# A change to a kernel

A Trainium2 kernel in raw Bass. Each change is traced through the code before it is run; then its result is given, and at the end why.

## The inputs

From the reference program:

~~~python
kernel_name = 'mk_adaln_attn_ffn_d1_seqx_r4_13d50c'
~~~

The reference program's inputs, by name, type and shape:

~~~text
x: float32 [2, 1024, 256]
cond_1024: float32 [2, 256]
mask_SxS_bk0: bool [1024, 1024]
L0_cond_score_w: float32 [256, 1]
L0_cond_score_b: float32 [1]
L0_attn_rms_w: float32 [256]
L0_attn_in_proj: float32 [256, 1024]
L0_attn_conv_w: float32 [512, 4]
L0_attn_conv_b: float32 [512]
L0_attn_x_proj: float32 [512, 48]
L0_attn_dt_w: float32 [16, 512]
L0_attn_dt_b: float32 [512]
L0_attn_A_log: float32 [512, 16]
L0_attn_D: float32 [512]
L0_attn_out_proj: float32 [512, 256]
L0_cond2_Wq: float32 [256, 256]
L0_cond2_Wk: float32 [256, 256]
L0_cond2_Wv: float32 [256, 256]
L0_cond2_Wt: float32 [256, 256]
L0_cond2_Wo: float32 [256, 256]
L0_ffn_w1_w: float32 [1024, 256]
L0_ffn_w1_s: float32 [1024]
L0_ffn_w2_w: float32 [1024, 256]
L0_ffn_w2_s: float32 [1024]
L0_ffn_h1_w: float32 [1024, 1024]
L0_ffn_h1_s: float32 [1024]
L0_ffn_h2_w: float32 [1024, 1024]
L0_ffn_h2_s: float32 [1024]
L0_ffn_w3_w: float32 [256, 1024]
L0_ffn_w3_s: float32 [256]
~~~

## The kernel

This version passes the check below. Parts that the changes do not touch are left out, as marked.

~~~python
import numpy as np
import concourse.bass as bass
from concourse import mybir
from concourse.alu_op_type import AluOpType as ALU
from contextlib import ExitStack
F32 = mybir.dt.float32
U8 = mybir.dt.uint8
I32 = mybir.dt.int32
ACT = mybir.ActivationFunctionType
AX = mybir.AxisListType
P = 128
B, S, DM = 2, 1024, 256
DI, NS, DR, KC = 512, 16, 16, 4
NH, HE = 16, 16
HID = 1024
KD = DM // P
CT = DI // P
T = 512
NT = T // P
HALVES = S // T
NCH = B * HALVES
NG = B * S // P
GB = S // P
KH = HID // P
QR = 32
# ... lines 26 to 32 stand in the diff
_at = 0
for _name, _n in (("rms_w", KD), ("conv_w", CT * KC), ("conv_b", CT), ("A_log", CT * NS), ("D", CT),
                  ("score_w", KD), ("cond", KD * B), ("score_b", 1), ("dt_one", 1), ("w1_s", KH), ("w2_s", KH), ("h1_s", KH),
                  ("h2_s", KH), ("w3_s", KD)):
    VEC[_name] = (_at, _at + _n)
    _at += _n
NVEC = _at
BROWS = 2
BSLOTS = 3
RING = 4
PIECES = NS // BROWS
PROLOGUE = {3: [("T", 0), ("T", 1)], 4: [("I", 0)], 5: [("I", 1)], 6: [("V", 0)], 8: [("V", 1)], 9: [("I", 2)], 10: [("I", 3)], 12: [("V", 2)],
            14: [("V", 3)], 16: [("X", 0)], 19: [("XT", 0), ("D", 0)], 20: [("D", 1)], 21: [("D", 2)], 22: [("D", 3)],
# ... lines 46 to 72 left out
def all_slots():
    head = [("T", 0, k) for k in range(KD)] + [("F", 0, 0)] + [("I", 0, m) for m in EARLY_I] + [("V", 0, m) for m in range(HEAD_CONV, CT)]
    head += [("X", 0, 0)] + [("D", 0, m) for m in range(CT)] + [("XT", 0, 0)]
    beside = [[] for _ in range(2 * NCH * NS)]
    for c in range(NCH):
        at = 2 * c * NS
# ... lines 79 to 83 left out
        else:
            for h, jobs in epilogue_slots(c - 1).items():
                beside[at + h] += jobs
        if c + 1 < NCH:
            for h, jobs in prologue_slots(c + 1).items():
                beside[at + h] += jobs
# ... lines 90 to 98 left out
    last = NCH - 1
# ... lines 100 to 106 left out
BATCH_STEPS = [f"{x}{i}" for i in range(GB // 2) for x in ("turn_x", "turn_x_out")]
# ... lines 108 to 121 left out
def turned(n, i):
    return NT * n + (LAST_TURNED if n == NCH * NS - 1 else TURNED).index(i) + 1
# ... lines 124 to 135 left out
        ("S", 1, 0): 3, ("MT", 1, 0): 2, ("W12", 0, 0): 3, ("WT", 0, 0): 3, ("H", 1, 0): 3, ("HT", 1, 0): 1,
        ("H", 2, 0): 3, ("HT", 2, 0): 1}
WARM_ZEROS = 8
WARM_HEAD = {"mag": 2, "V": 2, "X": 3}
def build(nc, x, w_in, w_out, w_x, w_dt, wq, wqT, wk, wvT, wtT, woT, w_outT, f1, f2, fh1, fh2, f3, mask, w1_s, w2_s, h1_s, h2_s, w3_s, vecs, consts, out):
    ctx = ExitStack()
    with ctx:
        def sb(name, shape, dt=F32):
            return ctx.enter_context(nc.sbuf_tensor(name, shape, dt))
        def sem(name):
            return ctx.enter_context(nc.semaphore(name))
        xt = sb("xt", [P, NG, DM])
        x1T = sb("x1T", [P, KD, S])
# ... lines 149 to 155 stand in the diff
        diag = sb("diag", [P, CT * KC * P])
        diagD = sb("diagD", [P, CT, P])
        xr = sb("xr", [P, CT * (T + KC - 1)])
        par = [sb(f"par{i}", [P, 4, CT * T]) for i in range(2)]
        scanmem = sb("scanmem", [P, BSLOTS * BROWS * T + RING * CT * T])
# ... lines 161 to 167 stand in the diff
        ss = sb("ss", [P, NG])
        cnt = sb("cnt", [P, NG])
        keep = sb("keep", [P, NG])
        keep1 = sb("keep1", [P, NG])
        scl = sb("scl", [P, NG])
        lnv = sb("lnv", [P, NG])
        fr = sb("fr", [P, 3, B])
        eps = sb("eps", [P, 1])
        half_b = sb("half_b", [P, CT])
        half_w = sb("half_w", [P, CT * KC])
        zero = sb("zero", [P, CT, KC - 1])
        tpD = sb("tpD", [P, KD, B, NH])
        u = sb("u", [P, KD, B * NH])
        a_sb = sb("a_sb", [P, GB, QR])
        wou = sb("wou", [P, CT, QR])
        g_sb = sb("g_sb", [P, KD, NH])
        qD = sb("qD", [P, KD, NH])
        r_sb = sb("r_sb", [P, KD, QR])
# ... lines 186 to 188 left out
        z_sb = sb("z_sb", [P, KD, QR])
# ... lines 190 to 197 left out
        ident = con[:, 0:P]
        bm = con[:, P:P + 2 * NH].rearrange("p (k h) -> p k h", k=KD)
        sel = con[:, P + 2 * NH:]
        sel_head, sel_w12, sel_h = sel[:, 0:NH], sel[:, P:P + 2 * NQ], sel[:, P + 2 * NQ:P + 2 * NQ + 2 * B]
        sel_batch = sel[:, P + 2 * NQ + 2 * B:]
        sel_same = sel[:, 0:P]
        a_x = wou[:, :, NH:QR]
        pT = a_sb
        def v(name):
            lo, hi = VEC[name]
            return vec[:, lo:hi]
        def xi(n):
            return par[n % 2][:, 0, :].rearrange("p (m t) -> p m t", m=CT)
# ... lines 211 to 216 left out
        def for_pool(n):
            room = xnT if n // NS == NCH - 1 else sm[:, :].rearrange("p (a t) -> p a t", t=T)
            return room[:, pool_sums(n) % 2, :]
        def scaling(n):
            return par[n % 2][:, 1, 0:NT * P].rearrange("p (i t) -> p i t", i=NT)
        win = wi[:, :].rearrange("p (k o) -> p k o", k=KD)
        Bb = scanmem[:, 0:BSLOTS * BROWS * T].rearrange("p (r t) -> p r t", t=T)
        hb = scanmem[:, BSLOTS * BROWS * T:].rearrange("p (r m t) -> p r m t", r=RING, m=CT)
# ... lines 225 to 253 left out
        last_slot = scanmem[:, BSLOTS * BROWS * T + (RING - 1) * CT * T:]
        scale_w12, scale_h1, scale_h2 = (last_slot[:, i * 512:(i + 1) * 512] for i in range(3))
        ff = last_slot[:, 3 * 512:3 * 512 + 2 * KH * QR].rearrange("p (a m q) -> p a m q", a=2, m=KH)
# ... lines 257 to 261 left out
        dA = ctx.enter_context(nc.psum_tensor("dA", [P, 2, T], F32))
        hT = ctx.enter_context(nc.psum_tensor("hT", [P, 2, DI], F32))
        yacc = ctx.enter_context(nc.psum_tensor("yacc", [P, 2, DI], F32))
        pp = ctx.enter_context(nc.psum_tensor("pp", [P, 2, 512], F32))
        brow = nc.dram_tensor("brow", [NCH, NS, T], F32, kind="Internal").ap()
        s_vec, s_w, s_aw, s_mrow, s_wout = sem("vec_in"), sem("w_in"), sem("aw_in"), sem("mrow_in"), sem("w_outT_in")
# ... lines 268 to 271 left out
        brow_out, out_done, gout_done = sem("brow_out"), sem("out_done"), sem("general_out_done")
# ... lines 273 to 326 left out
        def step(eng, b, name, i=None):
            if i is None:
                at = batch_base(b) + BATCH_STEPS.index(name)
                if at:
                    eng.wait_ge(chain, at)
# ... lines 332 to 337 left out
                ins.then_inc(self.s, 1)
                self.n += 1
                return self.n
            def after(self, n=None):
                self.eng.wait_ge(self.s, self.n if n is None else n)
        @block.sync
        def _(sp):
            def load_x(c):
                g = c * NT
                sp.dma_start(xt[:, g:g + NT, :], x[g * P:(g + NT) * P, :].rearrange("(g p) d -> p g d", p=P)).then_inc(s_x[c], 16)
            load_x(0)
            load_x(1)
            sp.dma_start(vec[:, :], vecs).then_inc(s_vec, 16)
# ... lines 351 to 357 stand in the diff
                sp.dma_start(aw[:, i, :, :], w.rearrange("(k p) o -> p k o", p=P)).then_inc(s_aw, 16)
            sp.dma_start(wt, wtT.rearrange("(k p) o -> p k o", p=P)).then_inc(s_aw, 16)
            sp.dma_start(wo[:, :, :], w_out.rearrange("(m p) o -> p m o", p=P)).then_inc(s_aw, 16)
            for q in range(NQ):
# ... lines 362 to 369 stand in the diff
                        sp.wait_ge(bx_ready, 2 * BROWS * (piece - BSLOTS + 1))
                    if piece == PIECES + BSLOTS:
                        sp.wait_ge(ranked, 3)
                        sp.dma_start(woutT, w_outT.rearrange("(k p) o -> p k o", p=P)).then_inc(s_wout, 16)
                    slot = piece % BSLOTS
                    src = brow[n:n + 1, j * BROWS:(j + 1) * BROWS, :].to_broadcast([P, BROWS, T])
                    sp.dma_start(Bb[:, slot * BROWS:(slot + 1) * BROWS, :], src).then_inc(bb_in[slot], 16)
            wait_full(sp, ("Z", NCH - 1, 3))
            sp.dma_start(W1, f1.rearrange("(k p) o -> p k o", p=P)).then_inc(s_ff1, 16)
            sp.dma_start(W2, f2.rearrange("(k p) o -> p k o", p=P)).then_inc(s_ff2, 16)
            sp.dma_start(W3, f3.rearrange("(k p) o -> p k o", p=P)).then_inc(s_ff3, 16)
            wait_full(sp, ("O", NCH - 2, 1))
            sp.dma_start(w3_row, w3_s.to_broadcast([P, DM])).then_inc(s_ff3, 16)
            sp.dma_start(H1, fh1.rearrange("(k p) o -> p k o", p=P)).then_inc(s_ffh1, 16)
            sp.wait_ge(hT_ready, NCH * NS * NT)
            for rows_, w in ((scale_w12[0:2 * QR, :], w1_s), (scale_w12[2 * QR:, :], w2_s)):
                for half in range(2):
                    sp.dma_start(rows_[half * QR:(half + 1) * QR, :], w[:, half * 512:(half + 1) * 512].to_broadcast([QR, 512])).then_inc(s_scales, 16)
            for rows_, w in ((scale_h1, h1_s), (scale_h2, h2_s)):
                for half in range(2):
                    sp.dma_start(rows_[half * 2 * QR:(half + 1) * 2 * QR, :], w[:, half * 512:(half + 1) * 512].to_broadcast([2 * QR, 512])).then_inc(s_scales, 16)
# ... lines 391 to 395 left out
            for g, tiles, made, count_ in ((0, 2, out_ready, 1), (2, 2, out_ready, 2), (NT, NT, out_ready, 3), (3 * NT, NT, pool_out_ready, 1), (2 * NT, NT, out_ready, 4)):
# ... lines 397 to 411 left out
        def _(pe):
            mm = nc.tensor.matmul
            def job_F(job, o):
                pe.wait_ge(s_vec, 32)
                for b in range(B):
                    for k in range(KD):
                        c0 = VEC["cond"][0] + k * B + b
                        last = mm(o[:, b:b + 1], vec[:, c0:c0 + 1].to_broadcast([P, P]), v("score_w")[:, k:k + 1], start=k == 0, stop=k == KD - 1)
                return last
            def job_TP(job, o):
                pe.wait_ge(s_aw, 16 * 7)
                cond = v("cond").rearrange("p (k b) -> p k b", k=KD)
                for m in range(KD):
                    for k in range(KD):
                        last = mm(o[:, m * B:(m + 1) * B], wt[:, k, m * P:(m + 1) * P], cond[:, k, :], start=k == 0, stop=k == KD - 1)
                return last
            def job_U(job, o):
                wait_read(pe, ("TP", 0, 0))
                for k in range(KD):
                    for m in range(KD):
                        last = mm(o[:, k * B * NH:(k + 1) * B * NH], aw[:, 0, m, k * P:(k + 1) * P], tpD[:, m, :, :], start=m == 0, stop=m == KD - 1)
                return last
            def job_T(job, o):
                _, n, k = job
                if n == 0:
# ... lines 437 to 439 left out
                    for i in range(NT):
                        last = nc.tensor.transpose(o[:, i * P:(i + 1) * P], xt[:, i, k * P:(k + 1) * P], ident)
                    return last
                pe.wait_ge(scaling_ready, NT * n)
                for i in range(NT):
                    last = mm(o[:, i * P:(i + 1) * P], xt[:, n * NT + i, k * P:(k + 1) * P], scaling(n)[:, i, :], start=True, stop=True)
                return last
            def in_proj(n, o, col):
                wait_read(pe, ("T", n, 1))
                for k in range(KD):
                    last = mm(o, win[:, k, col:col + P], xnT[:, k, :], start=k == 0, stop=k == KD - 1)
                return last
            def job_I(job, o):
                _, n, m = job
                if n == 0 and m == EARLY_I[0]:
                    wait_read(pe, ("T", n, 0))
                    pe.wait_ge(s_w, 48)
                return in_proj(n, o, m * P)
            def job_Z(job, o):
# ... lines 459 to 461 left out
                return in_proj(n, o, DI + m * P)
            def job_V(job, o):
                _, n, m = job
                if n:
                    pe.wait_ge(tap_ready, CT * (n - 1) + m + 1)
                    for k in range(KC - 1):
                        last = mm(o, dg[:, m, k, :], xr3[:, m, k:k + T], start=False, stop=k == KC - 2, skip_group_check=True)
                    return last
                wait_read(pe, ("I", n, m))
                pe.wait_ge(halo_ready, n + 1)
                if m == HEAD_CONV:
                    pe.wait_ge(diag_ready, CT * KC + CT)
                for k in range(KC):
                    last = mm(o, dg[:, m, k, :], xr3[:, m, k:k + T], start=k == 0, stop=k == KC - 1)
                return last
            def job_X(job, o):
                _, n, _ = job
                for m in range(CT):
                    if m in ended_by_vector(n):
                        wait_read(pe, ("V", n, m))
                    elif n:
# ... lines 483 to 501 stand in the diff
                return mm(o[:, m * P:(m + 1) * P], src, ident, start=False, stop=last, is_transpose=True, skip_group_check=True)
            def job_Y(job, o):
                _, e, i = job
                n = NS * (e + 1) - 1
                pe.wait_ge(mac_done, vector_sums(n, i))
                if i == 3 and by_pool(n):
                    pe.wait_ge(pool_sum_done, pool_sums(n))
                if e < NCH - 1:
                    for m in range(CT):
                        skip(o, e, i, m, m == 0)
                for m in range(CT):
                    last = add_turned(o, m, yTd[:, e % 2, i // 2, m * P:(m + 1) * P], True)
                return last
            def job_O(job, o):
# ... lines 516 to 518 left out
                for i in range(1 if e == NCH - 1 else 2):
# ... lines 520 to 525 left out
                    for m in range(CT):
                        last = mm(o[:, i * DM:(i + 1) * DM], dx(e)[:, m, t0:t0 + P], wo[:, m, :], start=m == 0, stop=m == CT - 1)
                return last
            def job_OU(job, o):
                pe.wait_ge(s_wout, 16)
                for m in range(CT):
                    for k in range(KD):
                        last = mm(o[:, m * NH:(m + 1) * NH], woutT[:, k, m * P:(m + 1) * P], u[:, k, NH:2 * NH], start=k == 0, stop=k == KD - 1)
                return last
            def job_AP(job, o):
# ... lines 536 to 539 left out
                for m in range(CT):
                    last = mm(o[m * QR:(m + 1) * QR, :], wou[:, m, :], dx(e)[:, m, :], start=True, stop=True, tile_position=(0, m * QR))
                return last
            def job_AT(job, o):
                wait_read(pe, ("AP", 1, 0))
                for i in range(NT):
                    last = mm(o[:, i * NH:(i + 1) * NH], apart[:, i * P:(i + 1) * P], sel_head, start=True, stop=True)
# ... lines 547 to 559 left out
            def turn_rows(o, e, j):
                for k in range(KD):
                    for i in range(2):
                        g = e * NT + j + 2 * i
                        last = nc.tensor.transpose(o[:, (2 * k + i) * P:(2 * k + i + 1) * P], xt[:, g, k * P:(k + 1) * P], ident)
# ... lines 565 to 572 left out
            def rows_times_u(o, b, h):
                for i in range(NT):
                    for k in range(KD):
                        t0 = h * T + i * P
                        last = mm(o[:, i * NH:(i + 1) * NH], x1T[:, k, t0:t0 + P], u[:, k, b * NH:(b + 1) * NH], start=k == 0, stop=k == KD - 1)
                return last
            def heads_by_rows(o, w, first, tiles):
                for i in range(tiles):
                    q = i % NQ * QR
                    last = mm(o[q:q + QR, 0:DM], w[:, i, :], xt[:, first + i, :], start=i < NQ, stop=i + NQ >= tiles, tile_position=(0, q))
                return last
            def features_up(o, src):
                for k in range(KD):
                    last = mm(o[:, k * NH:(k + 1) * NH], src[:, k * P:(k + 1) * P], sel_head, start=True, stop=True)
                return last
            def rows_by_heads(b, o, w):
                for k in range(KD):
                    for i in range(GB):
                        last = mm(o[:, k * NH:(k + 1) * NH], xt[:, b * GB + i, k * P:(k + 1) * P], w[:, i, 0:NH], start=i == 0, stop=i == GB - 1)
                return last
            def weight_by_heads(o, w, src):
                for m in range(KD):
                    for k in range(KD):
                        last = mm(o[:, m * NH:(m + 1) * NH], aw[:, w, k, m * P:(m + 1) * P], src[:, k, :], start=k == 0, stop=k == KD - 1)
                return last
            def job_G(job, o):
                _, b, h = job
                if (b, h) == (1, 1):
                    wait_read(pe, ("AT", 1, 0))
                    for i in range(NT):
# ... lines 603 to 605 left out
                return heads_by_rows(o, a_sb[:, h * NT:(h + 1) * NT, :], b * GB + h * NT, NT)
# ... lines 607 to 615 left out
            def job_S(job, o):
# ... lines 617 to 620 left out
                for k in range(KD):
                    for q in range(NQ):
                        last = mm(o[q * QR:(q + 1) * QR, 0:QT], r_sb[:, k, :], x1T[:, k, q * QT:(q + 1) * QT], start=k == 0, stop=k == KD - 1, tile_position=(0, q * QR))
                return last
            def job_MT(job, o):
                wait_read(pe, ("S", job[1], 0))
                return nc.tensor.transpose(o[:, 0:P], st_neg.to_broadcast([P, P]), ident)
            def job_PT(job, o):
                pe.wait_ge(p_ready, job[1] + 1)
                for i in range(QT // P):
                    last = nc.tensor.transpose(o[:, i * P:(i + 1) * P], p_q[:, i * P:(i + 1) * P], ident)
                return last
            def job_LT(job, o):
                pe.wait_ge(share_ready, job[1] + 1)
                return mm(o[:, 0:1], sel_same, st_share, start=True, stop=True)
            def job_YV(job, o):
                wait_read(pe, ("PT", job[1], 0))
                for i in range(QT // P):
                    for q in range(NQ):
                        last = mm(o[q * QR:(q + 1) * QR, 0:DM], pT[:, i * NQ + q, :], xt[:, job[1] * GB + q * QT // P + i, :], start=i == 0, stop=i == QT // P - 1,
                                  tile_position=(0, q * QR))
# ... lines 642 to 648 left out
            def job_WO(job, o):
                wait_read(pe, ("VV", job[1], 0))
                for m in range(KD):
                    for k in range(KD):
                        last = mm(o[:, m:m + 1], aw[:, 4, k, m * P:(m + 1) * P], ov[:, k:k + 1], start=k == 0, stop=k == KD - 1)
                return last
            def turned_back(o, chosen, halves, whole):
                n = chosen.shape[1]
                pe.wait_ge(half_row, halves)
                for c in range(NQ):
                    if c == NQ // 2:
                        wait_read(pe, whole)
                    last = mm(o[:, c * n:(c + 1) * n], row[:, c * P:(c + 1) * P], chosen, start=True, stop=True)
                return last
            def job_W12(job, o):
# ... lines 664 to 667 left out
                for k in range(KD):
                    for j in range(NQ):
                        w, half = (W1, W2)[j // 2], j % 2
                        last = mm(o[j * QR:(j + 1) * QR, :], z_sb[:, k, :], w[:, k, half * 512:(half + 1) * 512], start=k == 0, stop=k == KD - 1,
                                  tile_position=(0, j * QR))
# ... lines 673 to 675 left out
            def job_FL(job, o):
                pe.wait_ge(flag_row, 1)
                return nc.tensor.transpose(o[0:1, 0:P], flag[:, 0:1], ident)
            def job_H(job, o):
# ... lines 680 to 683 left out
                for i in range(KH // 2):
                    for j in range(NQ):
                        half, k = j // 2, 2 * i + j % 2
                        last = mm(o[j * QR:(j + 1) * QR, :], ff[:, layer - 1, k, :], w[:, k, half * 512:(half + 1) * 512], start=i == 0, stop=i == KH // 2 - 1,
                                  tile_position=(0, j * QR))
# ... lines 689 to 691 left out
            def job_W3(job, o):
                wait_read(pe, ("HT", 2, 0))
                pe.wait_ge(s_ff3, 32)
                for i in range(KH // NQ):
                    for j in range(NQ):
                        k = NQ * i + j
                        last = mm(o[j * QR:(j + 1) * QR, 0:DM], ff[:, 0, k, :], W3[:, k, :], start=i == 0, stop=i == KH // NQ - 1, tile_position=(0, j * QR))
                return last
            def job_FB(job, o):
                wait_read(pe, ("W3", 0, 0))
                return mm(o[:, 0:DM], sel_batch[:, job[1]:job[1] + 1].to_broadcast([P, P]), row3, start=True, stop=True)
            jobs = dict(OU=job_OU, AP=job_AP, AT=job_AT, RX=job_RX, AX=job_AX, F=job_F, TP=job_TP, U=job_U, T=job_T, I=job_I, Z=job_Z, V=job_V, X=job_X, XT=job_XT, D=job_D, Y=job_Y,
                        O=job_O, R=job_R, A=job_A, G=job_G, GT=job_GT, M=job_M, RR=job_RR, S=job_S, MT=job_MT, PT=job_PT, LT=job_LT, YV=job_YV, YT=job_YT,
                        VV=job_VV, WO=job_WO, W12=job_W12, WT=job_WT, FL=job_FL, H=job_H, HT=job_HT, W3=job_W3, FB=job_FB)
            def keep_warm(products, dst=dA[:, 0, 0:P]):
                for _ in range(products):
                    mm(dst, ident, ident, start=True, stop=True)
            def wait_free(job):
                q = INDEX[job]
                name, n, m = job
                if n == 0 and name == "I":
                    if m < 2:
                        wait_read(pe, (("T", 0, 1), ("F", 0, 0))[m])
# ... lines 715 to 724 left out
            def transposes(n, i):
# ... lines 726 to 737 left out
                for m in range(CT):
                    last = nc.tensor.transpose(hT[:, i % 2, m * P:(m + 1) * P], hb[:, n % RING, m, i * P:(i + 1) * P], ident)
# ... lines 740 to 759 left out
            def last_transposes(i, ms):
# ... lines 761 to 765 left out
                for m in ms:
                    pe.wait_ge(scan_done, CT * n + m + 1)
                    last = nc.tensor.transpose(turned_bank(n, i)[:, m * P:(m + 1) * P], hb[:, n % RING, m, i * P:(i + 1) * P], ident)
                if ms[-1] == CT - 1:
                    last.then_inc(hT_ready, 1)
            def squares_turned(b, dst):
                for i in range(GB):
                    last = nc.tensor.transpose(dst[:, i // 4, (i % 4) * P:(i % 4 + 1) * P], ss[:, b * GB + i:b * GB + i + 1].to_broadcast([P, P]), ident)
                last.then_inc(mag_pe, 1)
            pe.wait_ge(pads_zero, 1)
            zeros = a_sb[:, :, :].rearrange("p i h -> p (i h)")
            for _ in range(WARM_ZEROS):
                mm(hT[:, 1, 0:GB * QR], zeros[:, 0:P], zeros, start=True, stop=True)
            for k in range(KD):
                run(("T", 0, k))
# ... lines 781 to 788 left out
            for i in range(NT):
                last = nc.tensor.transpose(hT[:, 0, i * P:(i + 1) * P], scl[:, i:i + 1].to_broadcast([P, P]), ident)
# ... lines 791 to 835 left out
            for job in TAIL:
                run(job)
                if job == ("FB", 0, 0):
                    mm(hT[:, 0, 0:DM], sel_batch[:, 1:2].to_broadcast([P, P]), row3, start=True, stop=True).then_inc(row_made, 1)
                keep_warm(WARM.get(job, 0))
            def general_batch(b):
                def did(ins):
                    ins.then_inc(chain, 1)
                for j in range(GB // 2):
                    step(pe, b, f"turn_x{j}")
                    for k in range(KD):
                        for i in range(2):
                            last = nc.tensor.transpose(pp[:, 0, (2 * k + i) * P:(2 * k + i + 1) * P], xt[:, b * GB + 2 * j + i, k * P:(k + 1) * P], ident)
                    did(last)
                step(pe, b, "a")
                for i in range(GB):
                    for k in range(KD):
                        last = mm(pp[:, 0, i * NH:(i + 1) * NH], x1T[:, k, i * P:(i + 1) * P], u[:, k, b * NH:(b + 1) * NH], start=k == 0, stop=k == KD - 1)
# ... lines 854 to 860 left out
                for j in range(2):
                    step(pe, b, f"s{j}")
                    for k in range(KD):
                        last = mm(pp[0:NH, 0, :], r_sb[:, k, 0:NH], x1T[:, k, j * 512:(j + 1) * 512], start=k == 0, stop=k == KD - 1)
                    did(last)
                for j in range(GB // 2):
                    step(pe, b, f"v{j}")
                    for i in range(2):
                        for k in range(KD):
                            t0 = (2 * j + i) * P
                            last = mm(pp[:, 0, i * DM:(i + 1) * DM], x1T[:, k, t0:t0 + P], aw[:, 3, k, :], start=k == 0, stop=k == KD - 1)
                    did(last)
                with pe.Fori(0, GB) as t:
                    for h in range(NH):
                        step(pe, b, f"row{h}", t)
                        for j in range(2):
                            last = mm(hT[:, j, :], ident[0:NH, h:h + 1].to_broadcast([NH, P]), sm[0:NH, j * 512:(j + 1) * 512], start=True, stop=True)
                        did(last)
                        step(pe, b, f"turn{h}", t)
                        for i in range(GB):
                            last = nc.tensor.transpose(yacc[:, i // 4, (i % 4) * P:(i % 4 + 1) * P], gsc[:, i * P:(i + 1) * P], ident)
                        did(last)
                        step(pe, b, f"pv{h}", t)
                        for i in range(GB):
                            last = mm(dA[:, 0, h * HE:(h + 1) * HE], gpT[:, i, :], gv[:, i, h * HE:(h + 1) * HE], start=i == 0, stop=i == GB - 1)
                        did(last)
                    step(pe, b, "turn_o", t)
                    for k in range(KD):
                        last = nc.tensor.transpose(pp[:, 0, k * P:(k + 1) * P], go[:, k * P:(k + 1) * P], ident)
                    did(last)
                    def layer(dst, w, src, outs_, ins_):
                        for m in range(outs_):
                            for k in range(ins_):
                                last = mm(dst(m), w[:, k, m * P:(m + 1) * P], src[:, k, :], start=k == 0, stop=k == ins_ - 1)
# ... lines 895 to 913 left out
                    for k in range(KD):
                        last = nc.tensor.transpose(pp[:, 1, k * P:(k + 1) * P], gf3[:, k, :], ident)
# ... lines 916 to 922 left out
        def _(act):
# ... lines 924 to 927 left out
            def ev_U(job, o):
                return A(u[:, :, :], o[:, 0:KD * B * NH].rearrange("p (k j) -> p k j", k=KD), ACT.Copy)
            def ev_T(job, o):
# ... lines 931 to 933 left out
                return A(xnT[:, k, :], o, ACT.Copy, scale=v("rms_w")[:, k:k + 1])
            def ev_I(job, o):
                _, n, m = job
                if m == 0:
                    if n:
                        act.wait_ge(conv_ready, HEAD_CONV)
                    if n % HALVES == 0:
                        wait_full(act, ("V", n - 1, 3))
                        A(xr3[:, :, 0:KC - 1], zero[:, :, :], ACT.Copy).then_inc(halo_ready, 1)
                    else:
# ... lines 944 to 946 left out
                        A(xr3[:, :, 0:KC - 1], xr3[:, :, T:T + KC - 1], ACT.Copy).then_inc(halo_ready, 1)
                    act.wait_ge(halo_ready, n + 1)
                if n == 0:
                    return A(xr3[:, m, KC - 1:], o, ACT.Copy)
                A(xr3[:, m, KC - 1:], o, ACT.Copy)
                A(o, o, ACT.Copy, scale=v("conv_w")[:, m * KC + KC - 1:m * KC + KC]).then_inc(tap_ready, 1)
                return None
            def ev_V(job, o):
                _, n, m = job
                if n >= 2:
                    wait_full(act, ("Y", n - 2, 3))
                    act.wait_ge(red_done, 2 * NS * (n - 1))
                if n == 0 and m == HEAD_CONV:
                    act.wait_ge(half_ready, 1)
                A(xi(n)[:, m, :], o, ACT.Identity, bias=half_b[:, m:m + 1], scale=0.5)
                if m not in ended_by_vector(n):
                    A(delta(n)[:, m, :], o, ACT.Tanh, bias=half_b[:, m:m + 1], scale=0.5).then_inc(freed(job), 1)
                    return None
                A(o, o, ACT.Tanh, bias=half_b[:, m:m + 1], scale=0.5).then_inc(product_tanh_ready, 1)
                return None
            def ev_X(job, o):
# ... lines 968 to 981 stand in the diff
            def ev_Z(job, o):
                _, n, m = job
                if n >= 2:
                    wait_read(act, ("Y", n - 2, 3))
                    wait_read(act, ("Y", n - 2, 1))
                    act.wait_ge(gated, 2 * (n - 1))
                A(gate(n)[:, m, :], o, ACT.Tanh, scale=0.5).then_inc(tanh_ready, 1)
                return None
            def ev_D(job, o):
                _, n, m = job
                A(delta(n)[:, m, :], o, ACT.Abs).then_inc(abs_ready, 1)
                return None
            def first_softplus(pair):
# ... lines 995 to 1005 left out
                A(d, d, ACT.Ln, bias=1.0).then_inc(head_sp_ready, 1)
            def softplus(n, m):
# ... lines 1008 to 1010 left out
                A(delta(n)[:, m, :], delta(n)[:, m, :], ACT.Ln, bias=1.0).then_inc(sp_ready, 1)
            def ev_R(job, o):
# ... lines 1013 to 1018 left out
                return A(dst, o.rearrange("p (k i t) -> p k i t", k=KD, i=2), ACT.Copy)
            def ev_OU(job, o):
                return A(wou[:, :, 0:NH], o[:, 0:CT * NH].rearrange("p (m h) -> p m h", m=CT), ACT.Copy, scale=0.5)
            def ev_AP(job, o):
                wait_read(act, ("PT", 0, 0))
                return A(apart, o, ACT.Copy)
            def ev_RX(job, o):
                return ev_R(("R", NCH - 1, job[2]), o)
            def ev_A(job, o):
# ... lines 1028 to 1030 left out
                return A(a_sb[:, h * NT:(h + 1) * NT, 0:NH], o[:, 0:NT * NH].rearrange("p (i h) -> p i h", i=NT), ACT.Copy)
            def ev_GT(job, o):
                return A(g_sb[:, :, :], o[:, 0:KD * NH].rearrange("p (k h) -> p k h", k=KD), ACT.Copy)
            def ev_RR(job, o, scale=-HE ** -0.5):
                return A(r_sb[:, :, 0:NH], o[:, 0:KD * NH].rearrange("p (k h) -> p k h", k=KD), ACT.Copy, scale=scale)
            def softmax(b):
                wait_read(act, ("S", b, 0))
                A(p_q, p_q, ACT.Exp, bias=st_neg, scale=-1.0, accum_out=st_sum).then_inc(p_ready, 1)
            def quarter_weight(b):
                wait_read(act, ("MT", b, 0))
                own.mark(A(st_w, st_neg, ACT.Exp, bias=st_top, scale=-1.0))
                act.wait_ge(p_ready, b + 1)
                own.after()
                A(st_share, st_sum, ACT.Copy, scale=st_w).then_inc(share_ready, 1)
            def ev_PT(job, o):
                quarter_weight(job[1])
                return A(pT[:, :, :], o[:, 0:GB * QR].rearrange("p (i h) -> p i h", i=GB), ACT.Copy)
            def ev_YV(job, o):
                wait_read(act, ("LT", job[1], 0))
                A(st_c, st_recip, ACT.Copy, scale=st_w).then_inc(c_ready, 1)
                act.wait_ge(c_ready, job[1] + 1)
                return A(y_row, o[:, 0:DM], ACT.Copy, scale=st_c)
            def ev_YT(job, o):
                return A(yv[:, :, :], o[:, 0:KD * NH].rearrange("p (k h) -> p k h", k=KD), ACT.Copy)
            def ev_WO(job, o):
                return A(z_sb[:, :, job[1]], o[:, 0:KD], ACT.Copy)
            def ev_HT(job, o):
                dst = ff[:, job[1] % 2, :, 0:B].rearrange("p (h c) b -> p c h b", h=2)
                return A(dst, o[:, 0:KH * B].rearrange("p (c h b) -> p c h b", c=NQ, h=2), ACT.Gelu)
            evs = dict(OU=ev_OU, AP=ev_AP, RX=ev_RX, HT=ev_HT, U=ev_U, T=ev_T, I=ev_I, V=ev_V, X=ev_X, XT=ev_XT, Z=ev_Z, D=ev_D, R=ev_R, A=ev_A, GT=ev_GT, RR=ev_RR,
# ... lines 1061 to 1079 left out
            def square(g):
                if g % NT == 0 or (g < GB and g % NT == 1):
                    act.wait_ge(s_x[g // NT], 16)
# ... lines 1083 to 1088 left out
            A(xr3[:, :, 0:KC - 1], zero[:, :, :], ACT.Copy).then_inc(halo_ready, 1)
            for k in range(KD):
                read(("T", 0, k))
            def rstd(b):
# ... lines 1093 to 1096 left out
                gs = slice(b * GB, (b + 1) * GB)
                own.mark(A(lnv[:, gs], ss[:, gs], ACT.Ln, bias=eps[:, :], scale=1.0 / DM))
# ... lines 1099 to 1106 left out
            A(scl_0, hT[:, 0, :], ACT.Copy).then_inc(scl_row, 1)
# ... lines 1108 to 1119 left out
            for i in range(2):
                A(magrow[:, i * 512:(i + 1) * 512], hT[:, i, :], ACT.Copy).then_inc(mag_act, 1)
# ... lines 1122 to 1134 left out
            def mul_step(n, i):
# ... lines 1136 to 1140 left out
                A(hc[:, e % 2, :], turned_bank(n, i), ACT.Copy, scale=CTs[:, c % 2, i, s:s + 1]).then_inc(mul_done, 1)
            def pool_mul_step(n):
                c, s = n // NS, n % NS
                if by_pool(n):
# ... lines 1145 to 1147 left out
                    A(for_pool(n), hT[:, 1, :], ACT.Copy, scale=CTs[:, c % 2, 3, s:s + 1]).then_inc(pool_mul_done, 1)
            def first_sum(n, i):
# ... lines 1150 to 1153 left out
                A(yTd[:, c % 2, i // 2, :], hT[:, 1, :], ACT.Copy, scale=CTs[:, c % 2, i, 0:1]).then_inc(first_sum_done, 1)
            def carry_step(n):
                c, s = n // NS, n % NS
                if c % HALVES == 0:
                    act.wait_ge(scan_done, CT * (n + 1))
                    A(carry[:, s, :], hb[:, n % RING, :, T - 1], ACT.Copy).then_inc(carry_done, 1)
# ... lines 1160 to 1185 left out
            for job in BESIDE[-1] + TAIL:
# ... lines 1187 to 1189 left out
                if job[0] == "WT":
                    wait_full(act, job)
                    src = bank(job)[:, 0:2 * KH * B].rearrange("p (c j b) -> p c j b", c=NQ, j=NQ)
                    A(ff_silu.rearrange("p (h c) b -> p c h b", h=2), src[:, :, 0:2, :], ACT.Silu).then_inc(silu_ready, 1)
                    act.preload_act_table(ACT.Gelu)
            act.wait_ge(row_made, 1)
            A(fb_row, hT[:, 0, 0:DM], ACT.Copy).then_inc(row_copied, 1)
            def general_batch(b):
                def did(ins):
                    ins.then_inc(chain, 1)
                for j in range(GB // 2):
                    step(act, b, f"turn_x_out{j}")
                    did(A(x1T[:, :, 2 * j * P:2 * (j + 1) * P], pp[:, 0, :].rearrange("p (k t) -> p k t", k=KD), ACT.Copy))
                step(act, b, "a_out")
                did(A(a_sb[:, :, 0:NH], pp[:, 0, 0:GB * NH].rearrange("p (i h) -> p i h", i=GB), ACT.Copy))
# ... lines 1205 to 1208 left out
                for j in range(2):
                    step(act, b, f"s{j}_out")
                    did(A(sm[0:NH, j * 512:(j + 1) * 512], pp[0:NH, 0, :], ACT.Copy))
                for j in range(GB // 2):
                    step(act, b, f"v_out{j}")
                    did(A(gv[:, 2 * j:2 * j + 2, :], pp[:, 0, :].rearrange("p (i o) -> p i o", i=2), ACT.Copy))
                with act.Fori(0, GB) as t:
                    for h in range(NH):
                        step(act, b, f"exp{h}", t)
                        did(A(gsc, gsc, ACT.Exp, bias=gst[:, 1:2], accum_out=gst[:, 2:3]))
                        step(act, b, f"turn_out{h}", t)
                        did(A(gpT, yacc[:, :, :].rearrange("p a (i t) -> p (a i) t", i=4), ACT.Copy))
                    step(act, b, "turn_o_out", t)
                    did(A(goT, pp[:, 0, 0:DM].rearrange("p (k t) -> p k t", k=KD), ACT.Copy))
                    step(act, b, "wo_out", t)
                    did(A(gz, pp[:, 0, 0:DM].rearrange("p (k t) -> p k t", k=KD), ACT.Copy))
# ... lines 1225 to 1235 left out
        def _(pool):
# ... lines 1237 to 1245 left out
            for m in range(CT):
                for k in range(KC):
                    nc.gpsimd.tensor_scalar(dg[:, m, k, :], ident, v("conv_w")[:, m * KC + k:m * KC + k + 1], 1.0, ALU.mult, ALU.mult).then_inc(diag_ready, 1)
            for m in range(CT):
                nc.gpsimd.tensor_scalar(diagD[:, m, :], ident, v("D")[:, m:m + 1], 1.0, ALU.mult, ALU.mult).then_inc(diag_ready, 1)
# ... lines 1251 to 1257 left out
            def input_step(n, pair):
# ... lines 1259 to 1265 left out
                if n >= RING:
                    pool.wait_ge(hT_ready, NT * (n - RING + 1))
# ... lines 1268 to 1270 left out
                ms = slice(2 * pair, 2 * pair + 2)
                nc.gpsimd.tensor_tensor(hb[:, n % RING, ms, :], dx(c)[:, ms, :], Bb[:, row:row + 1, :].to_broadcast([P, 2, T]), ALU.mult).then_inc(bx_ready, 1)
# ... lines 1273 to 1279 left out
            def conv_end(n, m):
                acc, t = xi(n)[:, m, :], delta(n)[:, m, :]
# ... lines 1282 to 1285 left out
            def row_scaling(n):
# ... lines 1287 to 1289 left out
                for i in range(NT):
                    g = n * NT + i
                    nc.gpsimd.tensor_scalar(scaling(n)[:, i, :], ident, scl[:, g:g + 1], 1.0, ALU.mult, ALU.mult).then_inc(scaling_ready, 1)
            def step_times_input(n, ms):
                for m in ms:
# ... lines 1295 to 1297 left out
                    nc.gpsimd.tensor_tensor(dx(n)[:, m, :], delta(n)[:, m, :], xi(n)[:, m, :], ALU.mult).then_inc(dx_ready, 1)
            def kept_rows():
                pool.wait_ge(s_mrow, 16 * NQ)
# ... lines 1301 to 1303 left out
                gs = slice(GB, 2 * GB)
# ... lines 1305 to 1326 left out
            pool.wait_ge(hT_ready, NCH * NS * NT)
            nc.gpsimd.memset(ff, 0.0).then_inc(ff_zero, 1)
            pool.wait_ge(row_copied, 1)
            g = 3 * NT
            nc.gpsimd.tensor_tensor(outs[:, 1, NT:2 * NT, :], xt[:, g:g + NT, :], fb_row[:, None, :].to_broadcast([P, NT, DM]), ALU.add).then_inc(pool_out_ready, 1)
        @block.vector
        def _(dve):
            V = nc.vector
            own = Own(dve, dve_own)
            def conv_taps(n, m, taps):
                acc = xi(n)[:, m, :]
                for k in taps:
                    if k == 0:
# ... lines 1340 to 1344 left out
                        tap = V.tensor_scalar(acc, xr3[:, m, 0:T], half_w[:, m * KC:m * KC + 1], half_b[:, m:m + 1], ALU.mult, ALU.add)
                    else:
                        own.after()
                        tap = V.scalar_tensor_tensor(acc, xr3[:, m, k:k + T], half_w[:, m * KC + k:m * KC + k + 1], acc, ALU.mult, ALU.add)
# ... lines 1349 to 1352 left out
            def conv_finish(n, m):
                dve.wait_ge(conv_tanh_ready, m + 1)
                V.scalar_tensor_tensor(xi(n)[:, m, :], delta(n)[:, m, :], 1.0, xi(n)[:, m, :], ALU.add, ALU.mult).then_inc(xi_ready, 1)
# ... lines 1356 to 1360 left out
            def gate_tile(e, i, o):
                for m in (CT - 2, CT - 1):
                    wait_read(dve, ("Z", e, m))
                t0 = slice(i * P, (i + 1) * P)
# ... lines 1365 to 1372 left out
            def ev_V(job, o):
# ... lines 1374 to 1377 left out
                return V.scalar_tensor_tensor(xi(n)[:, m, :], o, 1.0, xi(n)[:, m, :], ALU.add, ALU.mult)
# ... lines 1379 to 1382 left out
            def ev_D(job, o):
# ... lines 1384 to 1389 left out
                if n == 0 and m % 2:
                    wait_read(dve, ("D", 0, m - 1))
                    wait_read(dve, job)
                    ms = slice(m - 1, m + 1)
                    V.tensor_tensor(dx(0)[:, ms, :], delta(0)[:, ms, :], xi(0)[:, ms, :], ALU.mult).then_inc(dx_ready, 2)
# ... lines 1395 to 1397 left out
            def ev_O(job, o):
                _, e, j = job
                for i in range(1 if e == NCH - 1 else 2):
                    g = e * NT + j + 2 * i
                    last = V.scalar_tensor_tensor(xt[:, g, :], xt[:, g, :], keep1[:, g:g + 1], o[:, i * DM:(i + 1) * DM], ALU.mult, ALU.add)
                return last
            def ev_AX(job, o):
                rows_keep = keep1[:, 3 * NT:4 * NT]
                return V.tensor_tensor(a_x[:, :, :], o[:, 0:NT * NH].rearrange("p (i h) -> p i h", i=NT), rows_keep[:, :, None].to_broadcast([P, NT, NH]), ALU.mult)
            def ev_AT(job, o):
                wait_read(dve, ("AX", 1, 0))
                return V.tensor_tensor(a_sb[:, NT:2 * NT, 0:NH], o[:, 0:NT * NH].rearrange("p (i h) -> p i h", i=NT), a_x[:, :, :], ALU.add)
# ... lines 1410 to 1445 left out
            def ev_WT(job, o):
                dve.wait_ge(silu_ready, 1)
                dve.wait_ge(ff_zero, 1)
                src = o[:, 0:2 * KH * B].rearrange("p (c j b) -> p c j b", c=NQ, j=NQ)
                gate_, dst = ff_silu.rearrange("p (h c) b -> p c h b", h=2), ff[:, 0, :, 0:B].rearrange("p (h c) b -> p c h b", h=2)
                return V.tensor_tensor(dst, gate_, src[:, :, 2:4, :], ALU.mult)
            def ev_W3(job, o):
                return V.tensor_tensor(row3, o[:, 0:DM], w3_row, ALU.mult)
            def ev_FB(job, o):
                b = job[1]
                for at, tiles in ((0, 2), (2, 2), (NT, NT)) if b == 0 else ((0, NT),):
                    g = b * GB + at
                    V.tensor_tensor(outs[:, b, at:at + tiles, :], xt[:, g:g + tiles, :], o[:, None, 0:DM].to_broadcast([P, tiles, DM]), ALU.add).then_inc(out_ready, 1)
# ... lines 1459 to 1480 left out
            for i, g in enumerate(range(0, GB, 2)):
                if g % NT == 0:
                    dve.wait_ge(s_x[g // NT], 16)
# ... lines 1484 to 1496 left out
            for g in range(NT):
# ... lines 1498 to 1510 left out
            kept(slice(0, NT), 0)
# ... lines 1512 to 1521 left out
            for g in range(NT, GB):
# ... lines 1523 to 1525 left out
            kept(slice(NT, GB), 0)
# ... lines 1527 to 1554 left out
            def mac_step(n, i):
# ... lines 1556 to 1560 left out
                src, cs = turned_bank(n, i), CTs[:, c % 2, i, s:s + 1]
                wait_sum(dve, n - 1, i)
                V.scalar_tensor_tensor(dst, src, cs, dst, ALU.mult, ALU.add).then_inc(mac_done, 1)
# ... lines 1564 to 1589 left out
            def general_batch(b):
# ... lines 1591 to 1594 left out
                with dve.Fori(0, GB) as t:
# ... lines 1596 to 1611 left out
                    def by_row(dst, src, name, n):
                        return V.tensor_tensor(dst, src, v(name)[:, :, None].to_broadcast([P, n, P]), ALU.mult)
# ... lines 1614 to 1631 left out
            V.tensor_copy(flag[0:1, 0:1], flag_i[:, :]).then_inc(flag_ready, 1)
            with dve.If(dve.value_load(flag_i[0:1, 0:1], min_val=0, max_val=1)):
                for b in range(B):
                    general_batch(b)
def layout(i):
    def parts(name, a):
        a = np.asarray(a)
        n = a.shape[0] // P
        return a.reshape((n, P) + a.shape[1:]).swapaxes(0, 1).reshape(P, -1)
    cols = {
        "rms_w": i["L0_attn_rms_w"], "conv_w": i["L0_attn_conv_w"], "conv_b": i["L0_attn_conv_b"],
        "A_log": i["L0_attn_A_log"], "D": i["L0_attn_D"], "score_w": i["L0_cond_score_w"],
        "cond": np.asarray(i["cond_1024"]).T, "w1_s": i["L0_ffn_w1_s"], "w2_s": i["L0_ffn_w2_s"],
# ... lines 1645 to 1658 stand in the diff
        np.asarray(i["x"]).reshape(B * S, DM), np.asarray(i["L0_attn_in_proj"]), np.asarray(i["L0_attn_out_proj"]),
        x_proj, dt_rows, np.asarray(i["L0_cond2_Wq"]),
        np.asarray(i["L0_cond2_Wq"]).T, np.asarray(i["L0_cond2_Wk"]), np.asarray(i["L0_cond2_Wv"]).T,
        np.asarray(i["L0_cond2_Wt"]).T, np.asarray(i["L0_cond2_Wo"]).T, np.asarray(i["L0_attn_out_proj"]).T, np.asarray(i["L0_ffn_w1_w"]).T,
        np.asarray(i["L0_ffn_w2_w"]).T, np.asarray(i["L0_ffn_h1_w"]).T, np.asarray(i["L0_ffn_h2_w"]).T,
        np.asarray(i["L0_ffn_w3_w"]).T, np.asarray(i["mask_SxS_bk0"]), *(np.asarray(i[f"L0_ffn_{n}_s"]).reshape(1, -1) for n in ("w1", "w2", "h1", "h2", "w3")), np.concatenate(packed, axis=1),
        np.concatenate([eye, parts("heads", heads), *sel], axis=1),
    ]
def kernel(**inputs):
    import concourse.bacc as bacc
    from concourse.bass_utils import run_bass_kernel_spmd
    nc = bacc.Bacc("TRN2", target_bir_lowering=False, num_devices=1)
    arrays, args = {}, []
    for n, a in enumerate(layout(inputs)):
        a = np.ascontiguousarray(a)
# ... lines 1674 to 1678 left out
    return r.results[0]["out_0"].reshape(B, S, DM)
~~~

## The check

Each version is built for the chip and then run in the instruction-level simulator with its race detector on. The run must end, and the outputs must be finite and agree with the reference within bounds. A version can fail by a data race, a semaphore race, a deadlock, NaN or inf, wrong values, a read of memory that it has not written, or a refusal by the build. The simulator fills memory that was never written with NaN and refuses most reads of bytes that still belong to an earlier tile.

## Change 1, to the kernel above

~~~diff
--- before.py
+++ after.py
@@ -26,7 +26,8 @@
 NQ = P // QR
 NSEL = P + 2 * NQ + 2 * B + B
 QT = S // NQ
-XW = DR + 1 + 2 * NS
+XW = 2 * QR
+TH = T // 2
 FLT_MAX = float(np.finfo(np.float32).max)
 EPS = 1e-5
 VEC = {}
@@ -149,7 +150,7 @@
         wi = sb("wi", [P, KD * 2 * DI])
         wo = sb("wo", [P, CT, DM])
         wx = sb("wx", [P, CT, XW])
-        wdt = sb("wdt", [DR + 1, DI])
+        wdt = sb("wdt", [QR + DR + 1, DI])
         aw = sb("aw", [P, 5, KD, DM])
         vec = sb("vec", [P, NVEC])
         con = sb("con", [P, P + 2 * NH + NSEL])
@@ -161,7 +162,7 @@
         hc = sb("hc", [P, 2, T])
         xnT = sb("xnT", [P, KD, T])
         yTd = sb("yTd", [P, 2, 2, DI])
-        dbc = sb("dbc", [XW, T])
+        dbc = sb("dbc", [P, TH])
         CTs = sb("CTs", [P, 2, NT, NS])
         carry = sb("carry", [P, NS, CT])
         Aneg = sb("Aneg", [P, CT * NS])
@@ -351,7 +352,8 @@
             sp.dma_start(con[:, :], consts).then_inc(s_vec, 16)
             sp.dma_start(win, w_in.rearrange("(k p) o -> p k o", p=P)).then_inc(s_w, 16)
             sp.dma_start(wx[:, :, :], w_x.rearrange("(m p) o -> p m o", p=P)).then_inc(s_w, 16)
-            sp.dma_start(wdt[:, :], w_dt).then_inc(s_w, 16)
+            for i in range(2):
+                sp.dma_start(wdt[i * QR:i * QR + DR + 1, :], w_dt).then_inc(s_w, 16)
             load_x(2)
             load_x(3)
             for i, w in enumerate((wq, wqT, wk, wvT, woT)):
@@ -362,8 +364,9 @@
                 sp.dma_start(mrow[q * QR:(q + 1) * QR, :], mask[0:1, q * QT:(q + 1) * QT].to_broadcast([QR, QT])).then_inc(s_mrow, 16)
             for n in range(NCH):
                 wait_read(sp, ("X", n, 0))
-                sp.dma_start(brow[n], dbc[DR + 1:DR + 1 + NS, :]).then_inc(brow_out, 16)
-                sp.wait_ge(brow_out, 16 * (n + 1))
+                for i in range(2):
+                    sp.dma_start(brow[n][:, i * TH:(i + 1) * TH], dbc[(2 + i) * QR:(2 + i) * QR + NS, :]).then_inc(brow_out, 16)
+                sp.wait_ge(brow_out, 32 * (n + 1))
                 for j in range(PIECES):
                     piece = PIECES * n + j
                     if piece >= BSLOTS:
@@ -483,19 +486,24 @@
                         pe.wait_ge(pool_xi_ready, len(POOL_ENDS) * (n - 1) + m + 1)
                     else:
                         pe.wait_ge(xi_ready, m + 1)
-                    last = mm(o[0:XW, :], wx[:, m, :], xi(n)[:, m, :], start=m == 0, stop=m == CT - 1)
+                    for q in range(NQ):
+                        part, half = q // 2, q % 2
+                        last = mm(o[q * QR:(q + 1) * QR, 0:TH], wx[:, m, part * QR:(part + 1) * QR], xi(n)[:, m, half * TH:(half + 1) * TH], start=m == 0, stop=m == CT - 1,
+                                  tile_position=(0, q * QR))
                 return last
             def job_XT(job, o):
                 _, n, _ = job
                 wait_read(pe, ("X", n, 0))
-                w = XW
-                for i in range(NT):
-                    last = nc.tensor.transpose(o[:, i * w:(i + 1) * w], dbc[:, i * P:(i + 1) * P], ident[0:w, 0:w])
+                for i in range(TH // P):
+                    last = nc.tensor.transpose(o[:, i * P:(i + 1) * P], dbc[:, i * P:(i + 1) * P], ident)
                 return last
             def job_D(job, o):
                 _, n, m = job
                 wait_read(pe, ("X", n, 0))
-                return mm(o, wdt[:, m * P:(m + 1) * P], dbc[0:DR + 1, :], start=True, stop=True)
+                for i in range(2):
+                    rows = slice(i * QR, i * QR + DR + 1)
+                    last = mm(o[:, i * TH:(i + 1) * TH], wdt[rows, m * P:(m + 1) * P], dbc[rows, :], start=True, stop=True, tile_position=(i * QR, 0))
+                return last
             def skip(o, e, i, m, first):
                 mm(o[:, m * P:(m + 1) * P], diagD[:, m, :], xi(e)[:, m, i * P:(i + 1) * P], start=first, stop=False, skip_group_check=True)
             def add_turned(o, m, src, last):
@@ -968,14 +976,14 @@
                 _, n, _ = job
                 if n:
                     wait_full(act, ("D", n - 1, 3))
-                    act.wait_ge(brow_out, 16 * n)
-                return A(dbc[:, :], o[0:XW, :], ACT.Identity, bias=v("dt_one")[0:XW, :])
+                    act.wait_ge(brow_out, 32 * n)
+                return A(dbc[:, :], o[:, 0:TH], ACT.Identity, bias=v("dt_one"))
             def ev_XT(job, o):
                 _, n, _ = job
                 if n >= 2:
                     act.wait_ge(mac_done, vector_sums(NS * (n - 1) - 1, 3))
-                w = XW
-                return A(CTs[:, n % 2, :, :], o[:, 0:NT * w].rearrange("p (i w) -> p i w", i=NT)[:, :, DR + 1 + NS:w], ACT.Copy)
+                src = o[:, 0:TH].rearrange("p (j q w) -> p q j w", j=TH // P, q=NQ)[:, 2:NQ, :, NS:2 * NS]
+                return A(CTs[:, n % 2, :, :].rearrange("p (q j) s -> p q j s", q=2), src, ACT.Copy)
             def conv_tanh(n, m):
                 act.wait_ge(conv_ready, m + 1)
                 A(delta(n)[:, m, :], xi(n)[:, m, :], ACT.Tanh).then_inc(conv_tanh_ready, 1)
@@ -1645,14 +1653,14 @@
         "h1_s": i["L0_ffn_h1_s"], "h2_s": i["L0_ffn_h2_s"], "w3_s": i["L0_ffn_w3_s"],
     }
     packed = [np.broadcast_to(np.asarray(i["L0_cond_score_b"]).reshape(1, 1), (P, 1)) if n == "score_b" else
-              (np.arange(P) == DR).astype(np.float32).reshape(P, 1) if n == "dt_one" else parts(n, cols[n]) for n in VEC]
+              (np.isin(np.arange(P), (DR, QR + DR))).astype(np.float32).reshape(P, 1) if n == "dt_one" else parts(n, cols[n]) for n in VEC]
     eye = np.eye(P, dtype=np.float32)
     quad, at = np.arange(P)[:, None] // QR, np.arange(P)[:, None] % QR
     def chosen(n, which):
         return (np.arange(n)[None, :] == which).astype(np.float32)
     sel = [np.tile(chosen(QR, at), (1, NQ)), chosen(2 * NQ, np.where(at < B, 2 * quad + at, -1)), chosen(2 * B, np.where(at < B, quad // 2 * B + at, -1)), chosen(B, at)]
     x_proj = np.asarray(i["L0_attn_x_proj"])
-    x_proj = np.concatenate([x_proj[:, :DR], np.zeros((DI, 1), np.float32), x_proj[:, DR:]], axis=1)
+    x_proj = np.concatenate([x_proj[:, :DR], np.zeros((DI, QR - DR), np.float32), x_proj[:, DR:]], axis=1)
     dt_rows = np.concatenate([np.asarray(i["L0_attn_dt_w"]), np.asarray(i["L0_attn_dt_b"]).reshape(1, -1)], axis=0)
     heads = (np.arange(DM)[:, None] // HE == np.arange(NH)[None, :]).astype(np.float32)
     return [
~~~

### Trace

1. Hunks in order.
 - XW goes from 49 to 2*QR = 64, and TH = 256 is new.
 - `wdt` grows from 17 to 49 partitions of 512 floats.
 - `dbc` goes from [49, 512] to [128, 256].
 - The load of `w_dt` becomes two DMAs on `s_w`, into rows 0:17 and 32:49.
 - The store to `brow[n]` becomes two DMAs on `brow_out`, with the wait at 32*(n+1).
 - `job_X` becomes four column-tiled products per m.
 - `job_XT` becomes two full transposes.
 - `job_D` becomes two row-tiled products into one bank.
 - `ev_X` writes 128 partitions and waits for 32*n. `ev_XT` reads a new view.
 - On the host, `dt_one` is 1 at partitions 16 and 48, and `x_proj` gets 16 zero columns.

2. Host widths. `x_proj` was 16 + 1 zero + 32 = 49 columns. Now it is 16 + 16 zeros + 32 = 64 = XW, which fits `wx` [P, CT, 64] and its load. Columns 0:16 are dt, 16:32 zero, 32:48 B, 48:64 C.

3. `job_X` layout. For q = 0..3, `part, half = q // 2, q % 2`.
 - q0 is part 0, times 0:256, partitions 0:32. q1 is part 0, times 256:512, partitions 32:64.
 - q2 is part 1, first half, partitions 64:96. q3 is part 1, second half, partitions 96:128.
 - Could the four open groups in one bank clear each other's bits? The Trainium skill's PSUM page says a first matmul clears the bank only on the 32-partition quadrants it writes. Each group owns one quadrant, and `start=m == 0` occurs once per quadrant, so the sums over m = 0..3 survive.
 - Output start partitions 0, 32, 64 and 96 match `(0, q * QR)`. All 128 contraction rows are used, so there is only one row tile.

4. `ev_X` reads `o[:, 0:TH]`, all of which `job_X` wrote, and adds `dt_one` as a [128,1] bias. Partitions 16 and 48 were zero columns of `x_proj`, so they become 1 and act as the bias row for `dt_b`. No partition of `dbc` stays unwritten.

5. `brow` store. i = 0 copies `dbc[64:80]` to times 0:256, and i = 1 copies `dbc[96:112]` to 256:512. These rows are B in the two halves. The counts are 32 after n = 0, 64 after n = 1 and 128 after n = 3. SP waits for 32*(n+1) before issuing anything for the next chunk, so at most two DMAs are in flight and the wait needs both in full. `ev_X` at n = 1 waits for 32 and at n = 3 for 96, and those counts include every earlier store. This semaphore was updated at both printed waits.

6. `job_XT`. Transpose i puts time within the half on partitions and the 128 dbc rows on columns i*128 onward. The view `(j q w)` has j = 2, q = 4, w = 32. The slice `2:NQ` takes the part 1 quadrants and `NS:2 * NS` takes C. Destination `(q j)` gives token tile 2*half + j: half 0 yields 0 and 1, half 1 yields 2 and 3. Shapes are [128, 2, 2, 16] on both sides. The values match the old CTs.

7. `job_D` values. For i = 0, rows 0:17 of `wdt` meet `dbc[0:17]`, times 0:256. For i = 1, rows 32:49 meet `dbc[32:49]`, times 256:512. The start partitions 0 and 32 match `(i * QR, 0)`. The second `start=True` clears bits but not data, and neither half accumulates, so the numbers are right.

8. `job_D` bank use. May two row tiles write one bank? Both outputs cover the same 128 partitions of one 2 KiB bank. The Trainium skill's PSUM page states that two TensorE writes from different row tiles of one tiling mode into one bank and quadrant raise a collision, even at separate columns. The tiles (0,0) and (32,0) are different row tiles, and no wait stands between the two `mm` calls. This is a hazard on silicon. Whether the check's detector reports it is not shown by the printed lines.

9. `s_w` totals. Before, `win`, `wx` and `wdt` gave 3 × 16 = 48. Now there are `win`, `wx`, `wdt` rows 0:17 and `wdt` rows 32:49, so 64. Which wait uses them? `job_I` at n = 0 and m == EARLY_I[0] has `wait_read(pe, ("T", n, 0))` and `pe.wait_ge(s_w, 48)`. No hunk touches that line, so it stays at 48.

10. Is 48 still a sound count? All four DMAs are issued by SP back to back, with no wait between them. The DMA page of the Trainium skill says that completion is not FIFO per issuing engine, and that DMAs in flight sharing one semaphore can fill each other's counts.
 - The small wdt loads (17 rows of 2 KiB) split over one engine each, since 17 has no larger divisor up to 16. For each, the sequencer posts 15 at once. That gives 30 before their data lands.
 - The remaining 18 can come from part of `win` (128 partitions, 16 engines) and part of `wx`. Hence 48 can be reached while `win` or `wx` is incomplete, or while the second `wdt` copy is missing.
 - The wait can be met by different sets of increments, which the old count of 48 out of 48 excluded.

11. Does something later close it? `job_X` waits only for xi readiness before reading `wx`. `job_D` waits only for `("X", n, 0)` before reading `wdt`. Neither waits on `s_w` for 64. Left-out lines may contain other `s_w` waits, but an unchanged wait in the passing code could not have asked for more than 48 without hanging there. So no wait on `s_w` orders the fourth DMA's write before `job_D` reads rows 32:49.

12. Space. `wdt` keeps 2048 bytes per partition, `dbc` falls from 2048 to 1024, and `wx` grows by 4*15*4 = 240. The net is a saving of 784 bytes.

13. Weighing. The layout, the transposes and `brow_out` hold up. The stale `wait_ge(s_w, 48)` against a total of 64 comes earliest, at the first `I` job. It is wrong on every schedule as a count, though the data often lands in time. The row-tile bank conflict in `job_D` comes later. The forecast is a semaphore race on `s_w`, with a data race as the next likeliest report.

Verdict before the run: it fails with a semaphore race (chance of passing: 8 in 100).

### Result

The version failed with a semaphore race.

~~~text
SemaphoreRace: PE (I-318) waits for semaphore $101 w_in >= 48, which can be met by SP (I-56) (incremented it to 16), SP (I-57) (incremented it to 32), SP (I-58) (incremented it to 48) and also by SP (I-57) (incremented it to 32), SP (I-58) (incremented it to 48), SP (I-59) (incremented it to 64): on hardware the wait may pass after either.
~~~

## Trying a fix

Steps 9 to 11 found this fault: PE (I-318) is the `pe.wait_ge(s_w, 48)` in `job_I`, while SP's I-56 to I-59 raise w_in to 64. A repair can count all four loads; this wait precedes every read of `win`, `wx` and `wdt` by PE.

~~~diff
--- before.py
+++ after.py
@@ -457,5 +457,5 @@
                 if n == 0 and m == EARLY_I[0]:
                     wait_read(pe, ("T", n, 0))
-                    pe.wait_ge(s_w, 48)
+                    pe.wait_ge(s_w, 64)
                 return in_proj(n, o, m * P)
             def job_Z(job, o):
~~~

Four loads give exactly 64, so no other set of increments meets the wait, and both copies of `wdt` land before `job_D`. Nothing on SP between these loads waits for PE, so no deadlock arises. Space and the `brow_out` counts are unchanged. The main risk is the pair of row tiles in `job_D` that write one PSUM bank: the hazard stays on the chip, and the check may report it now that the first fault no longer hides it. Chance of passing: 77 in 100.

The patched version failed with a data race.

~~~text
PsumBankConflict: PSUM bank conflict (core 0): PE WRITE(pp) and the earlier PE WRITE(pp) both use PSUM bank 6, partitions 0-31, and nothing orders them: the earlier instruction is PE instruction #80 and engine PE is only synchronized with PE instructions through #76. PSUM collision: two Tensor Engine matmuls from different row tiles (stationary operands at SBUF partitions 0 and 32, tiling mode 32x128) write the same PSUM bank quadrant (partitions 0-127 and 0-127) without ordering. The PE array runs different row tiles of one tiling mode concurrently; on trn2 this is NRT error 1004 (PSUM_COLLISION) at 4 or more fp32 columns per matmul and silently wrong sums at 1-2 columns. Order the two with a semaphore wait, or put them on different banks. (neuron-cc's scheduler fences such pairs, in a pass concourse does not run; Tile serializes the accesses to each PSUM bank.)
[cut]
~~~

### A second try, on top of the first

The run no longer reports the w_in race; another fault that it hid now shows, the one of step 8. The message, cut at its end, names two PE writes to `pp`, bank 6, from stationary rows 0 and 32: PE #80 is the earlier, and PE is synchronized only through #76. In `job_D` the first product contracts rows 0:17 and the second rows 32:49, both into all 128 partitions of `o`, with `tile_position=(i * QR, 0)` and no wait between them. Separate columns do not separate the bank. A repair can complete the first product before the second starts. An increment on that product and a PE wait do so and keep the new layout; a second bank would disturb the jobs and their readers. All other printed `tile_position` arguments have row 0.

~~~diff
--- before.py
+++ after.py
@@ -272,4 +272,5 @@
         bb_in = [sem(f"bb_in{i}") for i in range(BSLOTS)]
         brow_out, out_done, gout_done = sem("brow_out"), sem("out_done"), sem("general_out_done")
+        d_half_done = sem("d_half_done")
         job_full, tap_ready, conv_full = sem("job_full"), sem("tap_ready"), sem("conv_full")
         job_free = [sem("job_free0"), sem("job_free1")]
@@ -415,4 +416,5 @@
         def _(pe):
             mm = nc.tensor.matmul
+            d_half = Own(pe, d_half_done)
             def job_F(job, o):
                 pe.wait_ge(s_vec, 32)
@@ -504,4 +506,7 @@
                     rows = slice(i * QR, i * QR + DR + 1)
                     last = mm(o[:, i * TH:(i + 1) * TH], wdt[rows, m * P:(m + 1) * P], dbc[rows, :], start=True, stop=True, tile_position=(i * QR, 0))
+                    if i == 0:
+                        d_half.mark(last)
+                        d_half.after()
                 return last
             def skip(o, e, i, m, first):
~~~

Each `job_D` now marks its first product and waits for that count, so the two row tiles cannot overlap. Only PE raises the new semaphore, each increment is followed by its wait, and 16 jobs give a final count of 16. Nothing else must run for that wait to end, so no deadlock follows. The remaining risks are one more semaphore, the left-out part of `Own`, and a further conflict with a neighbouring job that the cut message may hide. Chance of passing: 86 in 100.

The patched version passed the check.

The pass confirms the count of 64 together with the added wait in `job_D`, on no chip. Both patches are cures: the count covers all four loads, and the first product ends before the second starts. It gives up the overlap of the two row tiles in each of the 16 `D` jobs. `Own` was used through left-out lines, as that try's forecast said, and the pass bears that use out.

## Why change 1 failed

The first rule is the one of the Trainium skill's DMA page that step 10 names: where loads in flight together share a semaphore, a wait on it for less than their full total does not prove that all of them have landed. Before the change three loads gave exactly 48, so the wait needed them all.

The second rule comes from the skill's PSUM page: TensorE writes from different row tiles of one tiling mode must not meet in one bank and quadrant. Queue order does not keep them apart; completion of the first does. The old `job_D` issued one product per job, so it had no such pair.

A chip would be exposed to both (not run): to loads not yet landed when PE reads them, and to the collision error at 256 columns per product.

The trace in hindsight. The forecast was right, and by the real cause. Steps 9 and 10 decided it: 4 × 16 = 64 against 48, and 15 + 15 early increments plus 18 from `win` and `wx` make 48.

Step 8 named the second fault, and the run after the first try answered what it left open: the check does report the pair. Its words "even at separate columns" go further than the page, which states that for two different engines; for two row tiles it names one bank and quadrant. The run bears the hazard out, since the two products of `job_D` write columns 0:256 and 256:512. The patched version orders them by a wait.

Step 11 rested partly on left-out lines. The `brow_out` counts, the 784 bytes saved and the transposed view recount correctly.

To carry over. When a change adds a DMA to a semaphore shared by loads in flight, add up the new total and compare every wait on it. A wait below the total of the loads that can be in flight together at that wait can be met by the wrong set of them, even when they are issued in order on one queue. When it splits a product over row tiles of one tiling mode that would write one bank and quadrant, give each its own bank or put a wait or an explicit drain between the first and the second.
